# A change to a kernel

A Trainium2 kernel in raw Bass. Each change is traced through the code before it is run; then its result is given, and at the end why.

## The inputs

From the reference program:

~~~python
kernel_name = 'mk_seq_preln_d2_jaxref_r8_a732f0'
~~~

The reference program's inputs, by name, type and shape:

~~~text
L0_attn_resid_pre: float32 [2, 512, 256]
L0_attn_W_Q: float32 [16, 256, 128]
L0_attn_W_K: float32 [16, 256, 128]
L0_attn_W_V: float32 [16, 256, 128]
L0_attn_W_O: float32 [16, 128, 256]
L0_attn_b_Q: float32 [16, 128]
L0_attn_b_K: float32 [16, 128]
L0_attn_b_V: float32 [16, 128]
L0_attn_b_O: float32 [256]
L0_ffn_gate_weight: float32 [16, 256]
L0_ffn_expert_bias: float32 [16]
L0_ffn_gate_proj: float32 [16, 128, 256]
L0_ffn_up_proj: float32 [16, 128, 256]
L0_ffn_down_proj: float32 [16, 256, 128]
L0_ffn_shared_gate: float32 [128, 256]
L0_ffn_shared_up: float32 [128, 256]
L0_ffn_shared_down: float32 [256, 128]
L1_attn_q_w: float32 [256, 256]
L1_attn_k_w: float32 [256, 256]
L1_attn_v_w: float32 [256, 256]
L1_attn_q_b: float32 [256]
L1_attn_k_b: float32 [256]
L1_attn_v_b: float32 [256]
L1_attn_out_w: float32 [256, 256]
L1_attn_out_b: float32 [256]
L1_ffn_gate_w: float32 [16, 256]
L1_ffn_expert_bias: float32 [16]
L1_ffn_w_gate: float32 [16, 128, 256]
L1_ffn_w_up: float32 [16, 128, 256]
L1_ffn_w_down: float32 [16, 256, 128]
L1_ffn_sw_gate: float32 [128, 256]
L1_ffn_sw_up: float32 [128, 256]
L1_ffn_sw_down: float32 [256, 128]
~~~

## The kernel

This version passes the check below. Parts that the changes do not touch are left out, as marked.

~~~python
from contextlib import ExitStack
import numpy as np
import concourse.bass as bass
from concourse import mybir
ALU = mybir.AluOpType
ACT = mybir.ActivationFunctionType
AX = mybir.AxisListType
F32 = mybir.dt.float32
F32R = mybir.dt.float32r
BF16 = mybir.dt.bfloat16
P = 128
B, S, D = 2, 512, 256
T = B * S
NT = T // P
QT = S // P
DC = D // P
BANK = 512
LN_EPS = 1e-5
H0, DH0 = 16, 128
N0 = B * H0
SCALE0 = float(1.0 / np.sqrt(DH0))
E, I = 16, 128
# ... lines 23 to 28 left out
H1, DH1 = 16, 16
# ... lines 30 to 32 left out
STK = 64
ROWS_S = 3 * DH1
ROWS_M = ROWS_S + 2
PARTS = ((0, 0), (1, 0), (0, 1))
def fp(ap):
    return ap.bitcast(F32)
def build_program(nc, a, out):
    es = ExitStack()
    with es:
        sems = {}
        def sem(name):
            if name not in sems:
                sems[name] = es.enter_context(nc.semaphore(name))
            return sems[name]
        cursor = [(nc.sbuf_base + 31) // 32 * 32]
        def sb(name, shape, dt=F32):
            t = nc.alloc_sbuf_tensor_at(name, shape, dt, offset=cursor[0])
            size = int(np.prod(shape[1:])) * (2 if dt == BF16 else 4)
            cursor[0] += (size + 31) // 32 * 32
            return t
        x = sb("x", [P, NT, D])
        ident = sb("ident", [P, P])
        xn = sb("xn", [P, NT, D])
# ... lines 56 to 58 left out
        aT = sb("aT", [P, DC, T])
# ... lines 60 to 66 left out
        lower4 = sb("lower4", [P, GROUPS * GROUPS])
        ew_raw = sb("ew_raw", [P, 2, 3 * D])
        region = cursor[0]
# ... lines 70 to 76 stand in the diff
        wv = [sb(f"wv_{p}", [P, DC, DH0], F32R) for p in ("hi", "lo")]
        wo_raw = sb("wo_raw", [P, D])
        wo = [sb(f"wo_{p}", [P, D], F32R) for p in ("hi", "lo")]
        q_in = sb("q_in", [P, 2, S])
        q_sw = sb("q_sw", [P, 2, S])
        q_cos = sb("q_cos", [P, 2, S])
        q_sin = sb("q_sin", [P, 2, S])
        q_rot = sb("q_rot", [P, 2, 2, S])
# ... lines 85 to 91 left out
        den = sb("den", [P, QT])
        dene = sb("dene", [P, QT])
# ... lines 94 to 100 stand in the diff
        score = sb("score", [P, NT, E])
        biased = sb("biased", [P, NT, E])
# ... lines 103 to 120 left out
        ew = [sb(f"ew_{p}", [P, 2, 3 * D], F32R) for p in ("hi", "lo")]
# ... lines 122 to 129 left out
        w1_raw = sb("w1_raw", [P, 6, DC, D])
        w1 = [sb(f"w1_{p}", [P, 5, DC, D], F32R) for p in ("hi", "lo")]
# ... lines 132 to 134 left out
        bv1 = sb("bv1", [P, D])
        bo_b = sb("bo_b", [P, D])
        vx = sb("vx", [P, NT, H1, 2 * DH1])
        zst = sb("zst", [P, 2, S])
        znT = sb("znT", [P, QT, 2, 4 * DH1])
        zc = sb("zc", [P, B * DC, S])
# ... lines 141 to 148 left out
        rc, rs, rr = (sb(f"{name}", [P, 2, S]) for name in ("rc", "rs", "rr"))
        qk1 = [sb(f"qk1_{p}", [P, 2, DC, T], F32R) for p in ("hi", "lo")]
# ... lines 151 to 157 stand in the diff
        def wait(eng, name, value):
            if not known(value) or value > 0:
                eng.wait_ge(sem(name), value)
        def valid(n, count):
            return not known(n) or 0 <= n < count
        def ln_stats(dve, k, h):
            tiles = range(h * QT, (h + 1) * QT)
            for t in tiles:
                if k == 0:
                    dve.wait_ge(sem(f"x_ld{h}"), 16)
                else:
                    dve.wait_ge(sem("x_add"), 4 * (k - 1) + t // 2 + 1)
# ... lines 170 to 174 left out
            dve.tensor_scalar(vareps[:, tiles.start:tiles.stop], meanvar[:, tiles.start:tiles.stop, 1], LN_EPS, None,
                              ALU.add).then_inc(sem("ln_var"), 1)
        def ln_xn(dve, k, h):
            dve.wait_ge(sem("ln_rstd"), 2 * k + h + 1)
            for t in range(h * QT, (h + 1) * QT):
                dve.tensor_scalar(xn[:, t, :], x[:, t, :], meanvar[:, t, 0:1], rstd[:, t:t + 1],
                                  ALU.subtract, ALU.mult).then_inc(sem("xn"), 1)
        def ln_low(dve, k, h):
            for c in range(DC):
                g = DC * h + c
                dve.wait_ge(sem("xT_hi"), 2 * DC * k + g + 1)
                dve.tensor_tensor(xT_lo[:, c, h * S:(h + 1) * S], ps[:, 4 + g, :],
                                  fp(xT_hi[:, c, h * S:(h + 1) * S]), ALU.subtract).then_inc(sem("xT_lo"), 1)
# ... lines 188 to 202 left out
        def ln_pe(pe, k, halves=(0, 1)):
            if k == 0:
                pe.wait_ge(sem("ident"), 16)
            for h in halves:
                for c in range(DC):
                    pe.wait_ge(sem("xn"), k * NT + QT * (h + 1))
# ... lines 209 to 217 left out
        def back_pe(pe, name, count, banks, tiles):
            for i, bank in enumerate(banks):
                wait(pe, name, count)
                for t2 in range(2):
                    t = tiles[2 * i + t2]
                    for c in range(DC):
                        last = pe.transpose(ps[:, bank, t2 * D + c * P:t2 * D + (c + 1) * P],
                                            aT[:, c, t * P:(t + 1) * P], ident[:, :])
                last.then_inc(sem("back"), 1)
        def back_dve(dve, done, banks, tiles):
            for i, bank in enumerate(banks):
                dve.wait_ge(sem("back"), done + i + 1)
                t = tiles[2 * i]
                dve.tensor_tensor(x[:, t:t + 2, :], x[:, t:t + 2, :],
                                  ps[:, bank, :].rearrange("p (t d) -> p t d", t=2), ALU.add).then_inc(sem("x_add"), 1)
# ... lines 233 to 237 left out
        def of_tile(n, qi):
            return QT * (n - 1) + QORDER.index(qi) + 1
        def of_pair(n, t):
            return 2 * (n - 1) + t + 1
        def of_group(n, g):
            return len(TGROUP) * (n - 1) + g + 1
        def a0_pe(pe, i):
            if valid(i + 2, N0):
                n = i + 2
                b = n // H0 if known(n) else batch[0]
# ... lines 248 to 253 stand in the diff
                                         start=j == 0, stop=j == 3 * DC - 1)
                    last.then_inc(sem("q_ps"), 1)
            if valid(i + 1, N0):
                n = i + 1
                wait(pe, "q_rot", 2 * n + 2)
                wait(pe, "v_ev", n)
                wait(pe, "v0", n)
                for qi in QORDER:
                    wait(pe, "sgn", of_tile(n, qi))
                    bank, col = SPOT[qi]
                    pe.matmul(ps[:, bank, col:col + P * (qi + 1)], q_rot[:, par(1), 0, qi * P:(qi + 1) * P],
# ... lines 265 to 276 stand in the diff
                wait(pe, "w", QT * n + QT)
# ... lines 278 to 284 stand in the diff
                            kc = (QT - 1 - qi + j) * P
                            last = pe.transpose(ps[:, bank, col + (qi - j) * P:col + (qi - j + 1) * P],
                                                w[:, qi, kc:kc + P], ident[:, :])
                    last.then_inc(sem("wT_ps"), 1)
            if valid(i + 1, N0):
                n = i + 1
                b = n // H0 if known(n) else batch[0]
                wait(pe, "wv_lo", n + 1)
                wait(pe, "sgn", of_tile(n + 1, 3))
                for j in range(3 * DC):
                    c, (pw, px) = j // 3, PARTS[j % 3]
                    last = pe.matmul(ps[:, 2, :], wv[pw][:, c, :], (xT_hi, xT_lo)[px][:, c, b * S:(b + 1) * S],
                                     start=j == 0, stop=j == 3 * DC - 1)
                last.then_inc(sem("v_ps"), 1)
            if valid(i, N0):
# ... lines 300 to 302 left out
                for j in range(QT):
                    last = pe.matmul(ps[:, 7, j * P:S], v0[:, j * P:(j + 1) * P], wT[:, j, j * P:S],
                                     start=j == 0, stop=j == QT - 1, skip_group_check=True)
                last.then_inc(sem("pv"), 1)
            if valid(i + 1, N0):
# ... lines 308 to 312 left out
        def a0_act(act, i):
            if valid(i + 2, N0):
# ... lines 315 to 321 stand in the diff
            if valid(i + 3, N0):
                n = i + 3
# ... lines 324 to 326 left out
            if valid(i + 1, N0):
                n = i + 1
                for qi in QORDER:
# ... lines 330 to 334 left out
                    src = ps[:, bank, col:col + P * (qi + 1)]
                    act.activation(sabs[:, qi, ROW[qi]], src, ACT.Abs, scale=SCALE0).then_inc(sem("sabs"), 1)
                    wait(act, "w", of_tile(n - 1, qi))
                    act.activation(sgn[:, par(1), qi, ROW[qi]], src, ACT.Sign).then_inc(sem("sgn"), 1)
            if valid(i, N0):
# ... lines 340 to 347 left out
            if valid(i, N0):
# ... lines 349 to 351 left out
                act.activation(wo[0][:, :], wo_raw[:, :], ACT.Copy).then_inc(sem("wo_hi"), 1)
            if valid(i + 1, N0):
# ... lines 354 to 356 left out
                act.activation(vT[:, :], ps[:, 2, :], ACT.Identity,
                               bias=bqkv0[:, 2, bass.ds(n, 1)]).then_inc(sem("v_ev"), 1)
            if valid(i + 1, N0):
                n = i + 1
                for qi in QORDER:
                    wait(act, "nmax", of_tile(n + 1, qi))
                    wait(act, "w", of_tile(n, qi))
                    act.activation(ex[:, qi, ROW[qi]], sabs[:, qi, ROW[qi]], ACT.Exp,
                                   bias=nmax[:, qi:qi + 1]).then_inc(sem("ex"), 1)
            if valid(i, N0):
# ... lines 367 to 369 left out
                act.activation(z0[0][:, :], ps[:, 7, :], ACT.Copy).then_inc(sem("z_hi"), 1)
            if valid(i + 1, N0):
# ... lines 372 to 375 left out
            if valid(i + 2, N0):
                n = i + 2
                wait(act, "wv_ld", 16 * (n + 1))
# ... lines 379 to 406 stand in the diff
                dve.tensor_tensor(z0[1][:, :], ps[:, 7, :], fp(z0[0][:, :]), ALU.subtract).then_inc(sem("z_lo"), 1)
            if valid(i + 1, N0):
                n = i + 1
                wait(dve, "causal", 2 * n + 2)
                for qi in QORDER:
                    wait(dve, "ex", of_tile(n + 1, qi))
                    dve.scalar_tensor_tensor(out=ex[:, qi, ROW[qi]], in0=sgn[:, par(1), qi, ROW[qi]], scalar=0.0,
                                             in1=ex[:, qi, ROW[qi]], op0=ALU.not_equal, op1=ALU.mult,
                                             accum_out=den[:, qi:qi + 1]).then_inc(sem("den"), 1)
                wait(dve, "den", 4 * n + 4)
                dve.tensor_scalar(dene[:, :], den[:, :], 1e-6, None, ALU.add).then_inc(sem("dene"), 1)
                wait(dve, "dene", n + 1)
                dve.reciprocal(rden[:, :], dene[:, :]).then_inc(sem("rden"), 1)
            if valid(i + 1, N0):
# ... lines 421 to 423 left out
                for qi in QORDER:
                    dve.scalar_tensor_tensor(out=w[:, qi, ROW[qi]], in0=ex[:, qi, ROW[qi]], scalar=rden[:, qi:qi + 1],
                                             in1=sgn[:, par(1), qi, ROW[qi]], op0=ALU.mult, op1=ALU.mult).then_inc(sem("w"), 1)
        def a0_pool(pool, i):
            if valid(i + 3, N0):
                n = i + 3
# ... lines 430 to 435 stand in the diff
                pool.sem_inc(sem("signed"), 1)
                for t in (sabs, sgn[:, par(1)]):
                    diag = t[:, :, S - P:S]
                    pool.affine_select(out=diag, in_=diag, compare_op=ALU.is_ge, fill=0.0, base=0,
                                       pattern=[[0, QT], [-1, P]], channel_multiplier=1).then_inc(sem("causal"), 1)
# ... lines 441 to 449 stand in the diff
                pool.tensor_tensor(wo[1][:, :], wo_raw[:, :], fp(wo[0][:, :]), ALU.subtract).then_inc(sem("wo_lo"), 1)
            if valid(i + 2, N0):
                n = i + 2
                wait(pool, "wv_hi", n + 1)
                pool.tensor_tensor(wv[1][:, :, :], wv_raw[:, :, :], fp(wv[0][:, :, :]),
                                   ALU.subtract).then_inc(sem("wv_lo"), 1)
        def a0_sp(sp, i):
            def head(n):
                return n % H0 if known(n) else n - batch[0] * H0
            if valid(i + 2, N0):
                n = i + 2
                for t in range(2):
# ... lines 462 to 485 stand in the diff
            while i <= N0:
                if i in LOOPS0:
                    last, batch[0] = LOOPS0[i]
                    with eng.Fori(i // 2, last // 2) as r:
                        for k in range(2):
                            odd[0] = 1 - k
                            step(eng, 2 * r + 1 + k)
                    i = last + 1
# ... lines 494 to 535 stand in the diff
        GATE_UP = slice(0, 2 * D)
        DOWN = slice(2 * D, 3 * D)
        PER_LAYER = {"gw_ld": 16, "ebias_ld": 32, "ew_ld_0": 16 * (M + 1) // 2, "ew_ld_1": 16 * (M // 2),
                     "cwb_0": 16 * (E // 2), "cwb_1": 16 * (E // 2 - 1), "cwb_first": 2, "cwb_first_ps": 2, "cw_st": 32, "cwT": 2, "logits": 2, "scoreT": 2, "cwT_ps": NT, "gu": 2 * E, "gu_ps": 4 * M}
        ONCE = ("gw_hi", "gw_lo", "score_ps", "cw")
        TWICE = ("guw", "hid_hi", "hid_lo", "y", "silu")
        def wait_f(eng, f, name, value):
            if not known(value) or value > 0:
                eng.wait_ge(sem(name), value + f * PER_LAYER.get(name, 1 if name in ONCE else 2 * M if name in TWICE else M))
        def ffn_steps(eng, step):
            for m in range(2 * PAIR_LOOP[0]):
                step(m, m // 2, m % 2)
            with eng.Fori(*PAIR_LOOP) as r:
                for p in range(2):
                    step(2 * r + p, r, p)
            for m in range(2 * PAIR_LOOP[1], M + 1):
# ... lines 552 to 556 left out
        def ffn_sp(sp, f):
            sp.dma_start(gw_raw[:, :, :], a[f"gw{f}"]).then_inc(sem("gw_ld"), 16)
            sp.dma_start(ebias[:, :], a[f"ebias{f}"].partition_broadcast(P)).then_inc(sem("ebias_ld"), 16)
            sp.dma_start(lower4[:, :], a["lower4"].partition_broadcast(P)).then_inc(sem("ebias_ld"), 16)
            for m in range(2):
                sp.dma_start(ew_raw[:, m, :], a[f"ew{f}"][m]).then_inc(sem(f"ew_ld_{m}"), 16)
        def ffn_sp_run(sp, f):
            def load(m, p):
                src = a[f"ew{f}"][m + 2]
                wait_f(sp, f, "down_lo", m + 1)
                sp.dma_start(ew_raw[:, p, :], src).then_inc(sem(f"ew_ld_{p}"), 16)
# ... lines 568 to 572 left out
            def step(m, k, p):
                if not known(m) or 0 < m < M - 1:
                    src = cw_dram[f][bass.ds(m, 1), :].rearrange("e t -> (e t)").partition_broadcast(P)
                    wait_f(sp, f, "guw", 2 * m)
# ... lines 577 to 582 stand in the diff
                pe.wait_ge(sem("xT_lo"), DC * (2 * (2 * f + 1) + h + 1))
                for j in range(3 * DC):
                    c, (pw, px) = j // 3, PARTS[j % 3]
                    last = pe.matmul(ps[0:E, 2 + h, :], gw[pw][:, c, :], half_of((xT_hi, xT_lo)[px][:, c, :], h),
# ... lines 587 to 593 left out
            def weights():
                wait_f(pe, f, "cw", 1)
                for t in range(NT):
                    last = pe.transpose(ps[:, 2 + t // QT, t % QT * P:(t % QT + 1) * P],
                                        cw[:, t, 0:1].broadcast_to([P, P]), ident[:, :])
# ... lines 599 to 605 left out
            def gate_up(m, p, h):
                if known(m) and (m, h) == (2, 1):
# ... lines 608 to 610 left out
                if known(m) and m == 1:
# ... lines 612 to 614 left out
                for u in range(2):
                    for j in range(3 * DC):
                        c, (pw, px) = j // 3, PARTS[j % 3]
                        col = (u * DC + c) * P
                        last = pe.matmul(ps[:, 4 + 2 * h + u, :], ew[pw][:, p, col:col + P],
                                         half_of((xT_hi, xT_lo)[px][:, c, :], h), start=j == 0, stop=j == 3 * DC - 1)
                    last.then_inc(sem("gu_ps"), 1)
            def down(m, p, h):
# ... lines 623 to 625 left out
                first, end = known(m) and m == 0, known(m) and m == M - 1
                for c in range(DC):
                    for j, (pw, px) in enumerate(PARTS):
                        col = DOWN.start + c * P
                        last = pe.matmul(ps[:, 2 * h + c, :], ew[pw][:, p, col:col + P], hid[px][:, h, :],
                                         start=first and j == 0, stop=end and j == 2, skip_group_check=True)
                last.then_inc(sem("y"), 1)
            def step(m, k, p):
                for h in range(2):
                    if not known(m) or m < M and (m, h) != (2, 0):
                        gate_up(m, p, h)
                    if known(m) and m == 0 and h == 0:
                        logits(1)
                        scores()
                    if known(m) and m == 1 and h == 1:
                        gate_up(2, 0, 0)
                        weights()
                    if not known(m) or m > 0:
                        down(m - 1, 1 - p, h)
            ln_pe(pe, 2 * f + 1, (0,))
            wait_f(pe, f, "gw_lo", 1)
            logits(0)
# ... lines 648 to 654 stand in the diff
                act.activation(half_of(cwT, h), ps[0:E, 2 + h, :], ACT.Sigmoid).then_inc(sem("scoreT"), 1)
            def gate(m, h):
                wait_f(act, f, "gu_ps", 4 * m + 2 * h + 1)
                if known(m) and m == 1:
# ... lines 659 to 666 left out
            def step(m, k, p):
                runs = not known(m) or m < M
                if runs:
                    gate(m, 0)
                if not known(m) or m > 0:
                    hidden(m - 1, 1)
                if runs:
                    gate(m, 1)
                    if known(m) and m == 1:
# ... lines 676 to 680 left out
            for h in range(2):
                wait_f(act, f, "y", of_half(M, h))
                for c in range(DC):
                    act.activation(half_of(aT[:, c, :], h), ps[:, 2 * h + c, :], ACT.Copy).then_inc(sem("aT"), 1)
        def ffn_pool(pool, f):
# ... lines 686 to 689 left out
            def weighted(m, k, p, h):
# ... lines 691 to 696 left out
                pool.tensor_tensor(guw[:, h, :], gu[:, h, :], half_of(cwb[:, p, :], h),
                                   ALU.mult).then_inc(sem("guw"), 1)
# ... lines 699 to 711 left out
            def begin():
                wait_f(pool, f, "gw_hi", 1)
                pool.tensor_tensor(gw[1][:, :, :], gw_raw[:, :, :], fp(gw[0][:, :, :]), ALU.subtract).then_inc(sem("gw_lo"), 1)
# ... lines 715 to 722 left out
        def ffn_dve(dve, f):
# ... lines 724 to 730 left out
            def gated(m, h):
                wait_f(dve, f, "silu", of_half(m + 1, h))
                wait_f(dve, f, "gu_ps", 4 * m + 2 * h + 2)
                if known(m) and m == 0:
                    dve.tensor_tensor(guw[:, h, :], silu[:, h, :], ps[:, 5 + 2 * h, :], ALU.mult).then_inc(sem("guw"), 1)
                else:
                    if not known(m) or m > 1:
                        wait_f(dve, f, "guw", of_half(m, h))
                    dve.tensor_tensor(gu[:, h, :], silu[:, h, :], ps[:, 5 + 2 * h, :], ALU.mult).then_inc(sem("gu"), 1)
            def hidden(m, h):
                wait_f(dve, f, "hid_hi", of_half(m + 1, h))
                dve.tensor_tensor(hid[1][:, h, :], guw[:, h, :], fp(hid[0][:, h, :]), ALU.subtract).then_inc(sem("hid_lo"), 1)
            def step(m, k, p):
                runs, split = not known(m) or m < M, not known(m) or m + 1 < M
                if runs:
                    gated(m, 0)
                if not known(m) or m > 0:
# ... lines 748 to 750 left out
                if known(m) and m < 2:
                    next(route)
                if runs:
                    gated(m, 1)
                    high(m, k, p, "down", DOWN)
                    if known(m) and m == 1:
                        next(route)
                    hidden(m, 0)
                if known(m) and m == 0:
# ... lines 760 to 763 left out
                high(0, 0, 0, "gate", GATE_UP)
            route = ffn_route(dve, f)
# ... lines 766 to 772 stand in the diff
            ln_stats(dve, 2 * f + 1, 1)
            ln_low(dve, 2 * f + 1, 0)
            ln_xn(dve, 2 * f + 1, 1)
            ln_low(dve, 2 * f + 1, 1)
            ffn_steps(dve, step)
# ... lines 778 to 784 stand in the diff
                ins.then_inc(sem(f"route{f}"), 1)
                done[0] += 1
            def prev():
                dve.wait_ge(sem(f"route{f}"), done[0])
            def ranked(count, n, value, gt, eq, lower, rank):
                of_j = value.unsqueeze(2).broadcast_to([P, count, n, n])
                of_i = value.unsqueeze(3).broadcast_to([P, count, n, n])
# ... lines 792 to 795 left out
                then(dve.tensor_tensor(eq, eq, lower.unsqueeze(1).broadcast_to([P, count, n * n]), ALU.mult))
                prev()
                then(dve.tensor_tensor(gt, gt, eq, ALU.add))
                prev()
                then(dve.tensor_reduce(rank.rearrange("p (t i) -> p t i", i=n), sq[0], AX.X, ALU.add))
# ... lines 801 to 805 left out
            then(dve.tensor_tensor(biased[:, :, :], score[:, :, :], ebias[:, :].unsqueeze(1).broadcast_to([P, NT, E]), ALU.add))
# ... lines 807 to 856 left out
            dve.scalar_tensor_tensor(out=cw[:, :, :], in0=chosen[:, :, :], scalar=ROUTE_SCALE[f],
                                     in1=wrec[:, :].unsqueeze(2).broadcast_to([P, NT, E]),
                                     op0=ALU.mult, op1=ALU.mult).then_inc(sem("cw"), 1)
# ... lines 860 to 894 left out
        def turn_order():
# ... lines 896 to 912 left out
            return order + [("y", 2 * QT - 1), ("zT", QUADS - 1), ("zc", B * DC - 1)]
        TURNS = turn_order()
        def turn_bank(kind, n):
            return 8 - TURN_BANKS + TURNS.index((kind, n)) % TURN_BANKS
        def turn_wait(eng, kind, n):
            k = TURNS.index((kind, n)) - TURN_BANKS
# ... lines 919 to 921 left out
            if kind == "y":
                eng.wait_ge(sem("y_add"), n + 1)
            else:
                eng.wait_ge(sem({"max": "max", "taken": "nmT", "zT": "znT", "zc": "zc", "qk": "rs", "v": "v1"}[kind]), n + 1)
        def a1_sp(sp):
            sp.wait_ge(sem("x_add"), 4)
            sp.wait_ge(sem("ones_st"), 16 * 8)
            for part in range(6):
                sp.dma_start(w1_raw[:, part, :, :], a["w1"][:, part]).then_inc(sem(f"w1_ld{part // 2}"), 16)
            for dst, name in ((cos1, "cos1"), (sin1, "sin1")):
# ... lines 932 to 939 stand in the diff
                for part in range(2):
                    if part == 0:
# ... lines 942 to 946 left out
                    for j in range(3):
                        if PARTS[j][t] == part:
                            sp.dma_start(rows[:, j * DH1:(j + 1) * DH1, :],
                                         fp(qk1[part][:, t, mt, h * S:(h + 1) * S])).then_inc(sem("stk_st"), 16)
            def load(n):
                for t, dst in enumerate((qs, ks)):
                    sp.dma_start(fp(dst[:, n % SLOTS, :]), stk_dram[t][n * P:(n + 1) * P, :]).then_inc(sem(f"stage_ld{n % SLOTS}"), 16)
            def maxima(quad):
                sp.wait_ge(sem("nmT"), quad + 1)
                for pair in range(2):
                    for part in range(2):
                        sp.dma_start(fp(qs[ROWS_S + part:P:STK, (2 * quad + pair) % SLOTS, :]),
                                     fp(nmT[part * 16 + pair * 8:part * 16 + pair * 8 + 8, quad % 2, :])
# ... lines 960 to 973 left out
            for quad in range(QUADS):
# ... lines 975 to 983 left out
                if quad == 1:
                    stack(7)
                    sp.wait_ge(sem("stk_st"), 16 * 3 * 8)
                    sp.wait_ge(sem("x_add"), 8)
                    ffn_sp(sp, 1)
        def a1_pe(pe):
# ... lines 990 to 1009 left out
            def maximum(n):
                quad, j, qi = tile_at(n)
                slot, rows = head_rows(quad, j, ROWS_S)
# ... lines 1013 to 1051 left out
            def scores(n):
                s, j = divmod(n, HEADS)
                quad, kt = divmod(s, QT)
                slot_at, rows = head_rows(quad, j, ROWS_M)
# ... lines 1056 to 1060 left out
            def pv(s, j):
# ... lines 1062 to 1069 left out
                pe.matmul(ps[2 * DH1 * j:2 * DH1 * (j + 1), PV_BANK, :], vx[:, t, hd, :], e1[:, s % 2 * HEADS + j, :],
                          start=kt == 0, stop=kt == QT - 1, skip_group_check=True).then_inc(sem("pv1"), 1)
# ... lines 1072 to 1113 left out
            pe.wait_ge(sem("zc"), B * DC)
# ... lines 1115 to 1168 left out
        def a1_pool(pool):
# ... lines 1170 to 1176 left out
            for g in range(len(GROUPS1)):
# ... lines 1178 to 1183 left out
                pool.tensor_tensor(rr[:, g % 2, :], rc[:, g % 2, :], rs[:, g % 2, :], ALU.add).then_inc(sem("rr"), 1)
                if g >= LOW_DVE:
                    low(g)
            pool.wait_ge(sem("bo_ld"), 16)
            pool.wait_ge(sem("xn"), 3 * NT)
            for h in range(B):
                pool.tensor_tensor(x[:, h * QT:(h + 1) * QT, :], x[:, h * QT:(h + 1) * QT, :],
                                   bo_b[:, :].unsqueeze(1).broadcast_to([P, QT, D]), ALU.add).then_inc(sem("x_bo"), 1)
        def a1_dve(dve):
# ... lines 1193 to 1198 left out
            def group_half(g, sw, bank):
                t, mt, h = GROUPS1[g]
                dst, table = ((rc, cos1), (rs, sin1))[sw]
                dve.wait_ge(sem("qk1_ps"), 2 * g + sw + 1)
                wait(dve, "rr", g - 1)
                dve.scalar_tensor_tensor(out=dst[:, g % 2, :], in0=ps[:, bank, :],
                                         scalar=b1[:, 2 * t + sw, mt:mt + 1], in1=table[:, :],
                                         op0=ALU.add, op1=ALU.mult).then_inc(sem("rs"), 1)
            def v_pair(v, bank):
                dve.wait_ge(sem("v1_ps"), v + 1)
                dve.tensor_tensor(vx[:, 2 * v:2 * v + 2, :, 0:DH1],
                                  ps[:, bank, :].rearrange("p (t h d) -> p t h d", t=2, h=H1),
                                  bv1[:, :].rearrange("p (h d) -> p h d", h=H1).unsqueeze(1).broadcast_to([P, 2, H1, DH1]),
                                  ALU.add).then_inc(sem("v1"), 1)
# ... lines 1213 to 1225 left out
            def normal(quad):
# ... lines 1227 to 1231 left out
                dve.tensor_tensor(znT[:, :, quad % 2, :].rearrange("p i (j d) -> p i j d", j=HEADS), zt[:, :, :, 0:DH1],
                                  rd[:, :, :].unsqueeze(3).broadcast_to([P, QT, HEADS, DH1]), ALU.mult).then_inc(sem("znT"), 1)
# ... lines 1234 to 1243 left out
            def y_add(t, bank):
                dve.wait_ge(sem("y1"), t + 1)
                dve.tensor_tensor(x[:, t, :], x[:, t, :], ps[:, bank, 0:D], ALU.add).then_inc(sem("y_add"), 1)
                if t % 2 == 1:
                    dve.wait_ge(sem("y_add"), t + 1)
                    dve.sem_inc(sem("x_add"), 1)
# ... lines 1250 to 1260 left out
            for s in range(STEPS):
                for j in range(HEADS):
                    slot(s, j)
                if TAIL_Y <= s < TAIL_Y + QT:
                    t = s - TAIL_Y
                    if t == 0:
                        dve.wait_ge(sem("x_bo"), B)
# ... lines 1268 to 1270 left out
        def a1_end_dve(dve):
            for t in range(QT):
                dve.wait_ge(sem("y1"), QT + t + 1)
                dve.tensor_tensor(x[:, QT + t, :], x[:, QT + t, :], ps[:, tail_bank(t), 0:D], ALU.add).then_inc(sem("y_add"), 1)
                if t % 2 == 1:
                    dve.wait_ge(sem("y_add"), QT + t + 1)
                    dve.sem_inc(sem("x_add"), 1)
        block = es.enter_context(nc.Block())
        @block.sync
        def _(sp):
            def x_load(h):
                sp.dma_start(x[:, h * QT:(h + 1) * QT, :], a["x"].rearrange("(t p) d -> p t d", p=P)[:, h * QT:(h + 1) * QT, :]
                             ).then_inc(sem(f"x_ld{h}"), 16)
            x_load(0)
# ... lines 1285 to 1295 stand in the diff
            for h in range(2):
                sp.wait_ge(sem("x_add"), 4 * 4 - 2 + 2 * h)
                sp.dma_start(out.rearrange("(t p) d -> p t d", p=P)[:, h * QT:(h + 1) * QT, :],
                             x[:, h * QT:(h + 1) * QT, :]).then_inc(sem("out"), 16)
            sp.wait_ge(sem("out"), 32)
# ... lines 1301 to 1309 stand in the diff
            ffn_pe(pe, 1)
# ... lines 1311 to 1318 stand in the diff
            a1_act(act)
            ln_act(act, 3)
# ... lines 1321 to 1331 stand in the diff
            ffn_dve(dve, 1)
# ... lines 1333 to 1340 stand in the diff
            ffn_pool(pool, 1)
def _rope_tables():
# ... lines 1343 to 1345 left out
    cos0, sin0 = np.repeat(np.cos(f0), 2, 0), np.repeat(np.sin(f0), 2, 0)
    sin0[0::2] *= -1.0
# ... lines 1348 to 1351 left out
    return cos0, sin0, cos1, sin1
def _layout(i):
# ... lines 1354 to 1356 left out
    d = {"x": i["L0_attn_resid_pre"].reshape(T, D), "ident": np.eye(P, dtype=np.float32)}
    d["cos0"], d["sin0"], d["cos1"], d["sin1"] = _rope_tables()
    def heads(wt):
        return wt.reshape(H0, DC, P, DH0).transpose(0, 2, 1, 3)
    d["wqk0"] = np.stack([heads(i["L0_attn_W_Q"]), heads(i["L0_attn_W_K"])], axis=2)
    d["wv0"] = heads(i["L0_attn_W_V"])
    d["wo0"] = i["L0_attn_W_O"].reshape(H0, DH0, D)
    bias = np.stack([i["L0_attn_b_Q"], i["L0_attn_b_K"], i["L0_attn_b_V"]])
    d["bqkv0"] = np.tile(bias.transpose(2, 0, 1), (1, 1, B))
    d["bo0"] = i["L0_attn_b_O"].reshape(DC, P).T
# ... lines 1367 to 1377 left out
    swap = (np.arange(D) // DH1) * DH1 + (np.arange(D) + DH1 // 2) % DH1
# ... lines 1379 to 1395 left out
~~~

## The check

Each version is built for the chip and then run in the instruction-level simulator with its race detector on. The run must end, and the outputs must be finite and agree with the reference within bounds. A version can fail by a data race, a semaphore race, a deadlock, NaN or inf, wrong values, a read of memory that it has not written, or a refusal by the build. The simulator fills memory that was never written with NaN and refuses most reads of bytes that still belong to an earlier tile. The race detector takes semaphore waits and drains, with what follows from them, as order. Queue order serves between TensorE's matmuls and transposes, except in the row-tile case below; on another engine it does not order a compute instruction's write after an earlier compute instruction's read, whatever the distance. It also counts as data races, when nothing orders them, two engines on one PSUM bank and 32-partition quadrant, reads included; two matmuls from different row tiles of one tiling mode into one bank and quadrant; and two Pool instructions in which different Q7 cores both read or both write the same 16 partitions, the cores being counted from each operand's start partition. A wait on an engine's compute instruction covers its earlier compute instructions. Most reads of SBUF or PSUM bytes last written under another tensor's name are refused, padding included.

## Change 1, to the kernel above

~~~diff
--- before.py
+++ after.py
@@ -70,7 +70,7 @@
         cos0 = sb("cos0", [P, S])
         sin0 = sb("sin0", [P, S])
         bqkv0 = sb("bqkv0", [P, 3, N0])
-        bo0 = sb("bo0", [P, DC])
+        bo0_b = sb("bo0_b", [P, D])
         wqk_raw = sb("wqk_raw", [P, 2, DC, DH0])
         wqk = [sb(f"wqk_{p}", [P, 2, DC, DH0], F32R) for p in ("hi", "lo")]
         wv_raw = sb("wv_raw", [P, DC, DH0])
@@ -94,7 +94,6 @@
         rden = sb("rden", [P, QT])
         wT = sb("wT", [P, QT, S])
         z0 = [sb(f"z0_{p}", [P, S], F32R) for p in ("hi", "lo")]
-        zero_r = sb("zero_r", [P, S], F32R)
         ones_r = sb("ones_r", [P, S], F32R)
         l0_end = cursor[0]
         gw = [sb(f"gw_{p}", [P, DC, E], F32R) for p in ("hi", "lo")]
@@ -151,7 +150,7 @@
         assert cursor[0] <= nc.sbuf_usable_end
         ps = es.enter_context(nc.psum_tensor("ps", [P, 8, BANK], F32))
         cw_dram = [nc.dram_tensor(f"cw_dram{k}", (E, T), F32).ap() for k in range(2)]
-        bo_dram = nc.dram_tensor("bo_dram", (D,), F32).ap()
+        bo_dram = [nc.dram_tensor(f"bo_dram{k}", (D,), F32).ap() for k in range(2)]
         stk_dram = [nc.dram_tensor(f"stk_{t}", (N1 * P, S), F32).ap() for t in ("q", "k")]
         def known(v):
             return isinstance(v, int)
@@ -248,6 +247,7 @@
                 wait(pe, "wqk_lo", n + 1)
                 wait(pe, "wT_ev", 3 * (n - 2))
                 for t in range(2):
+                    wait(pe, "q_cos", of_pair(n, t))
                     for j in range(3 * DC):
                         c, (pw, px) = j // 3, PARTS[j % 3]
                         last = pe.matmul(ps[:, 5 + t, :], wqk[pw][:, t, c, :], (xT_hi, xT_lo)[px][:, c, b * S:(b + 1) * S],
@@ -265,12 +265,15 @@
                               q_rot[:, par(1), 1, 0:P * (qi + 1)], start=True, stop=True).then_inc(sem("s"), 1)
             if valid(i - 1, N0):
                 n = i - 1
+                first = known(n) and n % H0 == 0
                 wait(pe, "z_lo", n + 1)
                 wait(pe, "wo_lo", n + 1)
-                for c in range(DC):
+                if first and n > 0:
+                    wait(pe, "x_add", 2)
+                for t in range(QT):
                     for j, (pw, pz) in enumerate(PARTS):
-                        last = pe.matmul(ps[:, c, :], wo[pw][:, c * P:(c + 1) * P], z0[pz][:, :],
-                                         start=False, stop=j == 2, skip_group_check=True)
+                        last = pe.matmul(ps[:, t // 2, t % 2 * D:(t % 2 + 1) * D], z0[pz][:, t * P:(t + 1) * P], wo[pw][:, :],
+                                         start=first and t % 2 == 0 and j == 0, stop=j == 2, skip_group_check=True)
                 last.then_inc(sem("o"), 1)
             if valid(i, N0):
                 n = i
@@ -278,7 +281,7 @@
                 wait(pe, "z_lo", n)
                 for g, js in enumerate(TGROUP):
                     if g:
-                        wait(pe, "q_ev", of_pair(min(n + 3, N0) if known(n) else n + 3, g - 1))
+                        wait(pe, "q_cos", of_pair(min(n + 3, N0) if known(n) else n + 3, g - 1))
                     for j in js:
                         bank, col = TSPOT[j]
                         for qi in range(j, QT):
@@ -315,7 +318,6 @@
                 n = i + 2
                 for t in range(2):
                     wait(act, "q_ps", of_pair(n + 1, t))
-                    wait(act, "q_cos", of_pair(n, t))
                     wait(act, "q_sin", of_pair(n, t))
                     act.activation(q_in[:, t, :], ps[:, 5 + t, :], ACT.Identity,
                                    bias=bqkv0[:, t, bass.ds(n, 1)]).then_inc(sem("q_ev"), 1)
@@ -379,28 +381,19 @@
                 wait(act, "v_ps", n)
                 act.activation(wv[0][:, :, :], wv_raw[:, :, :], ACT.Copy).then_inc(sem("wv_hi"), 1)
         def a0_dve(dve, i):
-            def rotated(t):
-                n = i + 2
-                wait(dve, "q_cos", of_pair(n + 1, t))
-                wait(dve, "q_sin", of_pair(n + 1, t))
-                wait(dve, "s", QT * (n - 1))
-                dve.tensor_tensor(q_rot[:, par(2), t, :], q_cos[:, t, :], q_sin[:, t, :], ALU.add).then_inc(sem("q_rot"), 1)
             if valid(i + 2, N0):
                 n = i + 2
                 for t in range(2):
                     wait(dve, "q_ev", of_pair(n + 1, t))
                     wait(dve, "q_rot", of_pair(n, t))
-                    dve.tensor_tensor(q_cos[:, t, :], q_in[:, t, :], cos0[:, :], ALU.mult).then_inc(sem("q_cos"), 1)
+                    dve.scalar_tensor_tensor(out=q_cos[:, t, :], in0=ps[:, 5 + t, :], scalar=bqkv0[:, t, bass.ds(n, 1)],
+                                             in1=cos0[:, :], op0=ALU.add, op1=ALU.mult).then_inc(sem("q_cos"), 1)
             if valid(i + 1, N0):
                 n = i + 1
                 wait(dve, "causal", 2 * n + 1)
                 for qi in QORDER:
                     dve.tensor_reduce(nmax[:, qi:qi + 1], sabs[:, qi, ROW[qi]], AX.X, ALU.max,
                                       negate=True).then_inc(sem("nmax"), 1)
-            if valid(i + 2, N0):
-                rotated(0)
-            if valid(i + 2, N0):
-                rotated(1)
             if valid(i, N0):
                 n = i
                 wait(dve, "z_hi", n + 1)
@@ -430,6 +423,12 @@
                 wait(pool, "wqk_hi", n + 1)
                 pool.tensor_tensor(wqk[1][:, :, :, :], wqk_raw[:, :, :, :], fp(wqk[0][:, :, :, :]),
                                    ALU.subtract).then_inc(sem("wqk_lo"), 1)
+            if valid(i + 2, N0):
+                n = i + 2
+                for t in range(2):
+                    wait(pool, f"swap{t}", 32 * (n + 1))
+                    wait(pool, "q_rot", of_pair(n, t))
+                    pool.tensor_tensor(q_sin[:, t, :], q_sw[:, t, :], sin0[:, :], ALU.mult).then_inc(sem("q_sin"), 1)
             if valid(i + 1, N0):
                 n = i + 1
                 wait(pool, "sgn", QT * n + QT)
@@ -441,9 +440,10 @@
             if valid(i + 2, N0):
                 n = i + 2
                 for t in range(2):
-                    wait(pool, f"swap{t}", 32 * (n + 1))
-                    wait(pool, "q_rot", of_pair(n, t))
-                    pool.tensor_tensor(q_sin[:, t, :], q_sw[:, t, :], sin0[:, :], ALU.mult).then_inc(sem("q_sin"), 1)
+                    wait(pool, "q_cos", of_pair(n + 1, t))
+                    wait(pool, "q_sin", of_pair(n + 1, t))
+                    wait(pool, "s", QT * (n - 1))
+                    pool.tensor_tensor(q_rot[:, par(2), t, :], q_cos[:, t, :], q_sin[:, t, :], ALU.add).then_inc(sem("q_rot"), 1)
             if valid(i, N0):
                 n = i
                 wait(pool, "wo_hi", n + 1)
@@ -462,24 +462,24 @@
                     wait(sp, "q_ev", of_pair(n + 1, t))
                     for o in range(2):
                         sp.dma_start(q_sw[o:P:2, t, :], q_in[1 - o:P:2, t, :]).then_inc(sem(f"swap{t}"), 16)
-            if valid(i + 1, N0):
-                n = i + 1
+            if valid(i, N0):
+                n = i
                 src = a["wo0"][head(n)]
                 wait(sp, "wo_lo", n)
                 sp.dma_start(wo_raw[:, :], src).then_inc(sem("wo_ld"), 16)
+            if valid(i + 2, N0):
+                n = i + 2
+                src = a["wv0"][head(n)]
+                wait(sp, "wv_lo", n)
+                sp.dma_start(wv_raw[:, :, :], src).then_inc(sem("wv_ld"), 16)
             if valid(i + 4, N0):
                 n = i + 4
                 src = a["wqk0"][head(n)]
                 wait(sp, "wqk_lo", n)
                 sp.dma_start(wqk_raw[:, :, :, :], src).then_inc(sem("wqk_ld"), 16)
-            if valid(i + 3, N0):
-                n = i + 3
-                src = a["wv0"][head(n)]
-                wait(sp, "wv_lo", n)
-                sp.dma_start(wv_raw[:, :, :], src).then_inc(sem("wv_ld"), 16)
         batch = [0]
         odd = [0]
-        LOOPS0 = {1: (H0 - 6, 0), H0 + 1: (N0 - 6, 1)}
+        LOOPS0 = {3: (H0 - 6, 0), H0 + 3: (N0 - 6, 1)}
         def par(ahead):
             return (odd[0] + ahead) % 2
         def a0_steps(eng, step, at=None, i=-4):
@@ -494,42 +494,44 @@
                 else:
                     odd[0] = i % 2
                     step(eng, i)
-                    if at and i in (H0, N0):
-                        at(eng, i // H0 - 1)
+                    if at:
+                        at(eng, i)
                     i += 1
-        def a0_between_sp(sp, b):
-            if b > 0:
+        def a0_at_sp(sp, i):
+            if i == 2:
+                for k in range(2):
+                    sp.dma_start(bo_dram[k].rearrange("(c p) -> c p", p=P), a[f"bo{k}"].rearrange("p c -> c p"),
+                                 allow_slow_non_contiguous=True).then_inc(sem("bo_st"), 16)
+            if i == H0 - 4:
+                sp.wait_ge(sem("bo_st"), 32)
+                sp.dma_start(bo0_b[:, :], bo_dram[0].partition_broadcast(P)).then_inc(sem("bo0_ld"), 16)
+            if i == H0:
+                ffn_sp(sp, 0)
+        def ones_sp(sp, t, g):
+            rows = stk_dram[t].rearrange("(b h r) s -> b h r s", b=B, r=STK)
+            sp.wait_ge(sem("ones"), 1)
+            for h in range(B):
+                sp.dma_start(rows[h, g * H1 // 2:(g + 1) * H1 // 2, ROWS_S:STK, :],
+                             fp(ones_r[:, :])).then_inc(sem("ones_st"), 16)
+        def a0_at_pool(pool, i):
+            if i == H0 - 2:
+                pool.wait_ge(sem("bo0_ld"), 16)
+                pool.wait_ge(sem("xn"), NT)
+            if i in (H0 - 2, H0 - 1):
+                h = i - (H0 - 2)
+                pool.tensor_tensor(x[:, h * QT:(h + 1) * QT, :], x[:, h * QT:(h + 1) * QT, :],
+                                   bo0_b[:, :].unsqueeze(1).broadcast_to([P, QT, D]), ALU.add).then_inc(sem("x_bo0"), 1)
+        def a0_at_dve(dve, i):
+            if i not in (H0, N0):
                 return
-            ffn_sp(sp, 0)
-        def a1_early_sp(sp):
-            sp.wait_ge(sem("ones"), 1)
-            for t in range(2):
-                rows = stk_dram[t].rearrange("(b h r) s -> b h r s", b=B, r=STK)
-                for g in range(DC):
-                    for h in range(B):
-                        sp.dma_start(rows[h, g * H1 // 2:(g + 1) * H1 // 2, ROWS_S:STK, :],
-                                     fp(ones_r[:, :])).then_inc(sem("ones_st"), 16)
-            sp.dma_start(bo_dram.rearrange("(c p) -> c p", p=P), a["bo1"].rearrange("p c -> c p"), allow_slow_non_contiguous=True).then_inc(sem("bo_st"), 16)
-        def a0_zero_pe(pe, b):
-            if b == 0:
-                pe.wait_ge(sem("zero"), 1)
-            else:
-                pe.wait_ge(sem("x_add"), 2 * b)
-            for c in range(DC):
-                pe.matmul(ps[:, c, :], zero_r[:, 0:P], zero_r[:, :], start=True, stop=True, skip_group_check=True)
-        def a0_end_pe(pe, b):
-            back_pe(pe, "aT", 2 * b + 2, (0, 1), range(QT * b, QT * b + QT))
-            if b == 0:
-                a0_zero_pe(pe, 1)
-        def a0_end_act(act, b):
-            act.wait_ge(sem("o"), H0 * (b + 1))
-            for c in range(DC):
-                act.activation(aT[:, c, b * S:(b + 1) * S], ps[:, c, :], ACT.Identity,
-                               bias=bo0[:, c:c + 1]).then_inc(sem("aT"), 1)
-        def a0_end_dve(dve, b):
-            if b == 0:
-                back_dve(dve, 0, (0, 1), range(QT))
-            else:
+            h = i // H0 - 1
+            dve.wait_ge(sem("x_bo0"), h + 1)
+            dve.wait_ge(sem("o"), i)
+            for k in range(2):
+                t = QT * h + 2 * k
+                dve.tensor_tensor(x[:, t:t + 2, :], x[:, t:t + 2, :],
+                                  ps[:, k, :].rearrange("p (t d) -> p t d", t=2), ALU.add).then_inc(sem("x_add"), 1)
+            if i == N0:
                 ln_stats(dve, 1, 0)
         M = E + 1
         PAIR_LOOP = (2, (M - 3) // 2)
@@ -577,6 +579,9 @@
                     sp.dma_start(cwb[:, 1 - p, :], src).then_inc(sem(f"cwb_{1 - p}"), 16)
                 if not known(m) or 0 < m < M - 2:
                     load(m, p)
+                if f == 0 and known(m) and m in (2, 3, M - 3, M - 2):
+                    k = (2, 3, M - 3, M - 2).index(m)
+                    ones_sp(sp, k // 2, k % 2)
             ffn_steps(sp, step)
         def ffn_pe(pe, f):
             def logits(h):
@@ -648,7 +653,7 @@
             ln_pe(pe, 2 * f + 1, (1,))
             ffn_steps(pe, step)
             for h in range(2):
-                back_pe(pe, "aT", 4 * f + 6 + 2 * h, (4 + 2 * h, 5 + 2 * h), range(QT * h, QT * h + QT))
+                back_pe(pe, "aT", 4 * f + 2 + 2 * h, (4 + 2 * h, 5 + 2 * h), range(QT * h, QT * h + QT))
         def ffn_act(act, f):
             for h in range(2):
                 wait_f(act, f, "logits", h + 1)
@@ -766,7 +771,6 @@
             begin()
             if f == 0:
                 ln_xn(dve, 1, 0)
-                back_dve(dve, 2, (0, 1), range(QT, 2 * QT))
             else:
                 a1_end_dve(dve)
                 ln_xn(dve, 3, 0)
@@ -778,7 +782,7 @@
             if f == 0:
                 w1_high(dve)
             for h in range(2):
-                back_dve(dve, 4 * f + 4 + 2 * h, (4 + 2 * h, 5 + 2 * h), range(QT * h, QT * h + QT))
+                back_dve(dve, 4 * f + 2 * h, (4 + 2 * h, 5 + 2 * h), range(QT * h, QT * h + QT))
         def ffn_route(dve, f):
             done = [1]
             def then(ins):
@@ -932,8 +936,7 @@
                 sp.dma_start(dst[:, :], a[name]).then_inc(sem("tab1"), 16)
             sp.dma_start(b1[:, :, :], a["b1"]).then_inc(sem("tab1"), 16)
             sp.dma_start(bv1[:, :], a["bv1"].partition_broadcast(P)).then_inc(sem("tab1"), 16)
-            sp.wait_ge(sem("bo_st"), 16)
-            sp.dma_start(bo_b[:, :], bo_dram.partition_broadcast(P)).then_inc(sem("bo_ld"), 16)
+            sp.dma_start(bo_b[:, :], bo_dram[1].partition_broadcast(P)).then_inc(sem("bo_ld"), 16)
             def stack(g):
                 t, mt, h = GROUPS1[g]
                 rows = stk_dram[t].rearrange("(b h r) s -> b h r s", b=B, r=STK)[h, mt * H1 // 2:(mt + 1) * H1 // 2]
@@ -1285,11 +1288,10 @@
             sp.dma_start(ident[:, :], a["ident"]).then_inc(sem("ident"), 16)
             a0_sp(sp, -4)
             x_load(1)
-            for dst, name in ((cos0, "cos0"), (sin0, "sin0"), (bo0, "bo0")):
+            for dst, name in ((cos0, "cos0"), (sin0, "sin0")):
                 sp.dma_start(dst[:, :], a[name]).then_inc(sem("tab0"), 16)
             sp.dma_start(bqkv0[:, :, :], a["bqkv0"]).then_inc(sem("tab0"), 16)
-            a0_steps(sp, a0_sp, a0_between_sp, -3)
-            a1_early_sp(sp)
+            a0_steps(sp, a0_sp, a0_at_sp, -3)
             ffn_sp_run(sp, 0)
             a1_sp(sp)
             ffn_sp_run(sp, 1)
@@ -1301,9 +1303,8 @@
         @block.tensor
         def _(pe):
             ln_pe(pe, 0)
-            a0_zero_pe(pe, 0)
             pe.wait_ge(sem("xT_lo"), 2 * DC)
-            a0_steps(pe, a0_pe, a0_end_pe)
+            a0_steps(pe, a0_pe)
             ffn_pe(pe, 0)
             ln_pe(pe, 2)
             a1_pe(pe)
@@ -1311,8 +1312,8 @@
         @block.scalar
         def _(act):
             ln_act(act, 0)
-            act.wait_ge(sem("tab0"), 64)
-            a0_steps(act, a0_act, a0_end_act)
+            act.wait_ge(sem("tab0"), 48)
+            a0_steps(act, a0_act)
             ln_act(act, 1)
             ffn_act(act, 0)
             ln_act(act, 2)
@@ -1321,11 +1322,10 @@
             ffn_act(act, 1)
         @block.vector
         def _(dve):
-            dve.memset(zero_r[:, :].bitcast(F32), 0.0).then_inc(sem("zero"), 1)
             dve.memset(ones_r[:, :].bitcast(F32), 1.0).then_inc(sem("ones"), 1)
             ln_dve(dve, 0)
-            dve.wait_ge(sem("tab0"), 64)
-            a0_steps(dve, a0_dve, a0_end_dve)
+            dve.wait_ge(sem("tab0"), 48)
+            a0_steps(dve, a0_dve, a0_at_dve)
             ffn_dve(dve, 0)
             ln_dve(dve, 2)
             a1_dve(dve)
@@ -1333,8 +1333,8 @@
         @block.gpsimd
         def _(pool):
             ln_pool(pool, 0)
-            pool.wait_ge(sem("tab0"), 64)
-            a0_steps(pool, a0_pool)
+            pool.wait_ge(sem("tab0"), 48)
+            a0_steps(pool, a0_pool, a0_at_pool)
             ffn_pool(pool, 0)
             ln_pool(pool, 2)
             a1_pool(pool)
~~~

### Trace

1. Hunks in order.
   - `bo0` becomes `bo0_b` [P, D], and `zero_r` is dropped.
   - `bo_dram` becomes two DRAM tensors.
   - PE q projection (banks 5, 6) gains a `q_cos` wait.
   - The output projection becomes token-major in banks 0, 1. The transposes wait on `q_cos`.
   - ACT drops its `q_cos` wait. DVE computes `q_cos` from PSUM. `q_rot` moves to Pool, and `q_sin` moves earlier in Pool.
   - SP loads of `wo` and `wv` come one step later. `LOOPS0` starts at 3 and H0+3.
   - The `at` hooks run at every unrolled step: `bo_st`, `bo0_ld`, `x_bo0`, `x_add`.
   - `ones_sp` moves into FFN 0. `aT`, `back` and `tab0` counts are lowered.

2. Space. `bo0` took 32 bytes padded and `bo0_b` takes 1024, while 2048 bytes of `zero_r` go. `l0_end` falls by 1056 bytes, so there is no growth. `ones_r` shifts down and is read later, in FFN 0. Its reads are still counted by `sp.wait_ge(sem("ones_st"), 16 * 8)`, ahead of the `w1_raw`, `cos1` and `b1` loads. The lines that place the later tensors over `region` are left out; no printed write touches `ones_r` in FFN 0.

3. Loops. `Fori(3//2, 10//2)` gives r=1..4, so i=3..10. The second gives r=9..12, so i=19..26. Unrolled steps are i≤2, 11..18 and 27..32. Every hook index (2, 12, 14, 15, 16, 32) is unrolled. Heads n=0 and n=16 in the projection occur at i=1 and i=17, both known, so `first` is right. Inside the loops n=i-1 runs 2..9 and 18..25, and i+4 stays at most 14 and 30, so `batch[0]` holds.

4. Output projection. `z0[pz][:, t*P:(t+1)*P]` is [128 dh, 128 tokens] and `wo[pw]` is [128 dh, 256], both F32R. The result is tokens by D, which is what the residual needs. Does the odd half of a bank begin clean? For n=0, t=0, j=0 starts on bank 0 columns 0..255. The Trainium skill's PSUM page says a starting matmul clears the written-bits of the whole 2 KiB bank, so t=1, j=0 with `start=False` overwrites columns 256..511 and sets their bits. t=2 and t=3 do the same in bank 1. No second start falls in either bank until n=16, so heads 1..15 add. The removed zeroing matmul is not needed.

5. Hand-over of banks 0, 1. DVE at i=16 waits `o` 16; PE increments `o` once per head, and head 15 is done in step 16. It reads both banks and raises `x_add` to 2. PE at i=17 has `wait(pe, "x_add", 2)` before the starting matmul. At i=32 DVE waits `o` 32 and raises `x_add` to 4. FFN `down` reuses banks 0, 1 only after gate and hidden work that depends on `xn`, which DVE issues after those adds. Bank sharing closes.

6. Bias. SP at i=2 sends two DMAs to `bo_dram[0]` and `bo_dram[1]`, and at i=12 waits `bo_st` 32, the full total, before reading the first. The later read of `bo_dram[1]` follows that wait on the same sequencer, so losing the second wait is harmless. Pool at i=14 waits `bo0_ld` 16 and `xn` 8. The eight `xn` increments come after both loads of x and after all first-layer-norm reads. Its adds to tiles 0..3 and 4..7 raise `x_bo0` to 1 and 2. DVE waits 1 at i=16 and 2 at i=32, so the in-place writes are ordered and the bias is added once per half.

7. Bank 5+t, three engines. PE writes head n, ACT waits `q_ps` and reads, and DVE waits `q_ev` of_pair(n+1, t) and reads. ACT and DVE therefore never read one bank together; for t=1 they use bank 6. For the next write, n=1, t=0 waits `q_cos` 1; n=0 gives -1 and is skipped. Transposes of head i for g=1, 2 wait `q_cos` 2(i+2)+g, head i+2's own pair. At i=31 `min` gives 32, hence 63 and 64, and 64 increments exist. `TSPOT` is left out, but the original wait pairs g with t in the same way. ACT's next read of the bank follows a PE write that itself followed `q_cos`. No collision.

8. Did ACT need the dropped `q_cos` wait? `q_in` is now read only by the swap DMAs. ACT still waits `q_sin` of_pair(n, t), and Pool's `q_sin` followed `swap{t}` 32*n. So `q_in` and `q_sw` are both free before rewriting.

9. `q_rot` on Pool. It waits `q_cos` and `q_sin` for its own pair, and `s` at QT*(n-1), which covers head n-2 in the same parity slot. All operands are in SBUF, so Pool may do it. DVE rewrites `q_cos` after `q_rot` of_pair(n, t), and Pool rewrites `q_sin` after the same count. `par(2)` uses `odd[0]`, set while Pool's own stream is built. PE scores wait `q_rot` 2n+2. All closed.

10. Is there a cycle? In Pool step i, `q_sin` of head i+2 needs the swap, which needs `q_ev` from the start of ACT step i, which needs PE's first block and `q_sin` from step i-1. Then `sgn` of head i+1 needs PE scores of step i, which need `q_rot` of head i+1 from Pool step i-1. `q_rot` of head i+2 then needs the first DVE block of step i, which waits `q_rot` of head i+1, again step i-1. Within the step, PE's transposes need only that DVE block. No edge returns within the step.

11. SP order. At step i, `wo` head i waits `wo_lo` i and `wv` head i+2 waits `wv_lo` i+2, both ended in Pool step i-1. `wqk` head i+4 waits the first Pool block of step i, which uses the load from SP step i-1. At i=-2 `wv` head 0 is loaded, ahead of ACT's use in the same step. At i=0 `wo` head 0 is loaded, ahead of ACT's step 0 use. All 32 heads are loaded.

12. The new DVE operands. `in0` is the single PSUM input, `cos0` is in SBUF, and the scalar is `bqkv0[:, t, bass.ds(n, 1)]`, a [P, 1] fp32 pointer. A register-held column already serves ACT's bias; DVE has its own loop register. The Trainium skill allows a [P, 1] scalar on VectorE and does not restrict a register-held one. Three table DMAs give `tab0` 48, covering `bqkv0`.

13. Counts. `aT`: FFN 0 gives 2 and 4, FFN 1 gives 6 and 8, matching `4 * f + 2 + 2 * h`. `back`: bases 0, 2, 4, 6 match `4 * f + 2 * h`. `x_add` remains 4 per layer, so `ln_stats` for k=1 gets 1..4 and the final wait gets 16. `ones_sp` runs at m=2, 3, 14, 15, all known with `PAIR_LOOP` (2, 7), two DMAs each, giving 16*8.

14. Removed DVE waits (`q_sin`, `s`). The remaining DVE blocks have their own waits: `causal` for `nmax`, `ex`, `den` and `dene`. The `causal` chain also orders `nmax` rewriting after ACT's previous `ex`, since `sgn` of the next head follows it on ACT.

15. Weighing. No fault stands. The riskiest new access is DVE's read of bank 5+t, closed by `wait(dve, "q_ev", of_pair(n + 1, t))` on one side and PE's `q_cos` waits on the other. The remaining doubt is the register-held DVE scalar and the unseen layout over `ones_r`. The forecast is a pass.

Verdict before the run: it passes the check (chance of passing: 83 in 100).

### Result

The version passed the check. It also gave the right result on a Trainium2 chip.

## Why change 1 passed

A near version failed with a data race:

~~~text
PsumBankConflict: PSUM bank conflict (core 0): PE WRITE(ps) and the earlier DVE READ(ps) both use PSUM bank 5, partitions 0-31, and nothing orders them: the earlier instruction is DVE instruction #32 and engine PE is only synchronized with DVE instructions through #31.
[cut]
~~~

From that version to this one:

~~~diff
--- before.py
+++ after.py
@@ -248,4 +248,5 @@
                 wait(pe, "wT_ev", 3 * (n - 2))
                 for t in range(2):
+                    wait(pe, "q_cos", of_pair(n, t))
                     for j in range(3 * DC):
                         c, (pw, px) = j // 3, PARTS[j % 3]
~~~

The likeliest break was PSUM banks 5 and 6. The change makes DVE's `q_cos` product read `ps[:, 5 + t, :]` instead of `q_in`, so each bank now has one writer, PE, and two readers, ACT and DVE.

Three waits keep it ordered. DVE reads only after `wait(dve, "q_ev", of_pair(n + 1, t))`, so ACT's read of that bank is over. The transposes wait `q_cos` for the pair of group g. The next projection takes `wait(pe, "q_cos", of_pair(n, t))`: for n = 1, t = 0 that is 1, DVE's first product.

The near version lacks only that last line, and its run reports a PE write against an earlier DVE read on bank 5, with PE synchronized through DVE #31 and the read being #32. The message does not name source lines; likely the pair is head 1's projection at t = 0 against head 0's `q_cos` read. At that point PE's other waits, `wqk_lo` and `wT_ev` at 3 * (1 - 2), say nothing about DVE's read.

The deciding rule is the check's: two engines on one bank and quadrant must be ordered. The PSUM skill page describes the same collision on the chip. The near version's effect on a chip is not run.

The trace in hindsight. Step 7 decided it: it names the three engines on bank 5+t and the `q_cos` 1 wait for n=1, t=0, the line the near version lacks. Step 15 ranks the same access first. Step 7 leaves `TSPOT` as unprinted, step 2 the layout over `ones_r`, and step 12 the register-held scalar on DVE; the pass in the simulator and the right result on the chip settle these doubts for this kernel.

To carry over. When a change gives a PSUM bank a second reading engine, check that every later write to that bank, including the next round's matmul, is ordered after the new reader's read (here by PE's waits on `q_cos`) and that the two readers are ordered against each other.
